# A change to a kernel

A Trainium2 kernel in raw Bass. Each change is traced through the code before it is run; then its result is given, and at the end why.

## The inputs

The reference program's inputs, by name, type and shape:

~~~text
L0_attn_x: float32 [2, 1024, 256]
L0_attn_Wq: float32 [256, 256]
L0_attn_Wk: float32 [256, 256]
L0_attn_Wv: float32 [256, 256]
L0_attn_Wp: float32 [256, 256]
L0_attn_bp: float32 [256]
L0_ffn_W_fc: float32 [1024, 256]
L0_ffn_W_proj: float32 [256, 1024]
L1_attn_wq_a: float32 [192, 256]
L1_attn_q_a_ln_w: float32 [192]
L1_attn_wq_b: float32 [3072, 192]
L1_attn_wkv_a: float32 [128, 256]
L1_attn_kv_a_ln_w: float32 [64]
L1_attn_wkv_b: float32 [4096, 64]
L1_attn_wo: float32 [256, 2048]
L1_ffn_w1: float32 [704, 256]
L1_ffn_w2: float32 [704, 256]
L1_ffn_w3: float32 [256, 704]
~~~

## The kernel

This version passes the check below. Parts that the changes do not touch are left out, as marked.

~~~python
import concourse.bass as bass
from concourse import mybir
from contextlib import ExitStack
F32 = mybir.dt.float32
F32R = mybir.dt.float32r
BF16 = mybir.dt.bfloat16
ALU = mybir.AluOpType
ACT = mybir.ActivationFunctionType
AX = mybir.AxisListType
P = 128
B, T, E = 2, 1024, 256
NT = T // P
KE = E // P
HALF = 512
NCH = T // HALF
QC = 256
NQC = T // QC
# ... lines 18 to 22 left out
TOK_B = TOK_G // 2
# ... lines 24 to 28 left out
QHEAD = NOPE + ROPE
# ... lines 30 to 39 left out
LAG = 4
# ... lines 41 to 48 left out
    def sem(self, name):
        s = self.ctx.enter_context(self.nc.semaphore(f"{self.tag}_{name}"))
        self.sems.append(s)
        return s
# ... lines 53 to 66 left out
        self.engines = engines
# ... lines 68 to 93 left out
def pe_transposes(e, banks, ident, units, ready, turned, high, low):
    lows = 0
    seen = []
    for u, (srcs, _, lo) in enumerate(units):
# ... lines 98 to 102 left out
        for k, s in enumerate(srcs):
# ... lines 104 to 108 left out
def act_high(e, banks, units, turned, high):
    for u, (srcs, hi, _) in enumerate(units):
# ... lines 111 to 113 left out
def dve_low(e, banks, units, high, low):
    for u, (srcs, hi, lo) in enumerate(units):
# ... lines 116 to 119 left out
        e.tensor_tensor(lo, banks[u % len(banks)][0:m, 0:n], hi[0:m].bitcast(F32), ALU.subtract).then_inc(low, 1)
# ... lines 121 to 129 left out
def accumulate(e, out, products):
    for n, (a, b) in enumerate(products):
# ... lines 132 to 159 left out
def weights0(nc, C, W, Wq, Wk, Wv, Wp, Wfc, Wproj):
    with Phase(nc, "w0") as ph:
# ... lines 162 to 165 left out
        NG = NH0 * E // GRP
# ... lines 167 to 202 left out
        with nc.Block() as block:
# ... lines 204 to 218 left out
            def _(e):
                link = chained(e, step)
                def ternary(src, dst, came, made):
# ... lines 222 to 230 left out
                    link(e.tensor_tensor(pos[:, :, :], pos[:, :, :], neg[:, :, :], ALU.subtract))
# ... lines 232 to 241 left out
def layer_norm_engines(ph, C, x, came, xn, xt_h, xt_l, banks):
# ... lines 243 to 246 left out
    S = {n: ph.sem(n) for n in ("ln_step", "var_ready", "std_ready", "xn_ready", "turned", "high", "low")}
# ... lines 248 to 251 left out
    def dve(e, link):
        for tt in range(NT):
# ... lines 254 to 256 left out
        for tt in range(NT):
# ... lines 258 to 263 left out
        for tt in range(NT):
            e.tensor_scalar(xn[:, tt, :], x[:, tt, :], mv[:, tt, 0:1], rstd[:, tt:tt + 1],
                            ALU.subtract, ALU.mult).then_inc(S["xn_ready"], 1)
# ... lines 267 to 274 left out
def project0(ph, C, W, b, x_in, xt_h, xt_l, x, qk_d, v_d, bias, bp):
# ... lines 276 to 339 left out
    def project_vector(e, n):
        kind, mt, c = jobs[n]
        if kind == "qk":
            e.wait_ge(high, n + 1)
            at = slice(c * HALF, (c + 1) * HALF)
            e.scalar_tensor_tensor(out=stage_l[:, mt, at], in0=banks[n % 2][:, :], scalar=factor(mt),
                                   in1=stage_h[:, mt, at].bitcast(F32), op0=ALU.mult,
                                   op1=ALU.subtract).then_inc(low, 1)
# ... lines 348 to 353 left out
def feed0(ph, C, W, before, b, xt_h, xt_l, x, bias, acc_d):
# ... lines 355 to 363 left out
        ph.sem(n) for n in ("up", "relu", "squared", "high", "low", "fourth", "joined"))
    down, sums, root, step, biased, added, out = (
        ph.sem(n) for n in ("down", "sums", "root", "step", "biased", "added", "out"))
# ... lines 367 to 389 left out
                e.wait_ge(sem, value)
            e.wait_ge(joined, n)
            for i in range(4):
                tt = 4 * c + i
                e.matmul(ssq[:, tt:tt + 1], total[:, c, i * P:(i + 1) * P], C.ones[:, 0:1],
                         start=True, stop=True).then_inc(sums, 1)
        for n in range(len(jobs)):
            if n < before.jobs:
                before.project_tensor(e, n)
            lift(n)
            if n == before.jobs:
                drop(0)
        drop(NCH - 1)
    def scalar(e):
        def round_h(n):
            c, m = jobs[n]
            e.wait_ge(squared, n + 1)
            e.activation(h_h[:, c, m, :], h[:, n % RING, :], ACT.Copy).then_inc(high, 1)
            if n >= RING:
                e.wait_ge(joined, n - RING + 1)
            e.activation(sq[:, n % RING, :], h[:, n % RING, :], ACT.Square).then_inc(fourth, 1)
        for n, (c, m) in enumerate(jobs):
            if n < before.jobs:
                before.project_scalar(e, n)
            e.wait_ge(up, n + 1)
            if n >= RING:
                e.wait_ge(squared, n - RING + 1)
            e.activation(r[:, n % RING, :], up_banks[n % 2][:, :], ACT.Relu).then_inc(relu, 1)
            if n >= 2:
                round_h(n - 2)
        for n in range(len(jobs) - 2, len(jobs)):
            round_h(n)
        e.wait_ge(step, 1)
        e.activation(rms[:, :], ms[:, :], ACT.Sqrt).then_inc(root, 1)
    def gpsimd(e):
        for n, (c, m) in enumerate(jobs):
            e.wait_ge(relu, n + 1)
            if n >= RING:
                e.wait_ge(high, n - RING + 1)
                e.wait_ge(low, n - RING + 1)
                e.wait_ge(fourth, n - RING + 1)
            e.tensor_tensor(h[:, n % RING, :], r[:, n % RING, :], r[:, n % RING, :], ALU.mult).then_inc(squared, 1)
    def vector(e):
        for tt in range(NT):
            e.tensor_tensor(x[:, tt, :], x[:, tt, :], bias[:, :], ALU.add).then_inc(biased, 1)
        def join(n):
            c, m = jobs[n]
            e.wait_ge(high, n + 1)
            e.tensor_tensor(h_l[:, c, m, :], h[:, n % RING, :], h_h[:, c, m, :].bitcast(F32),
                            ALU.subtract).then_inc(low, 1)
            e.wait_ge(fourth, n + 1)
            if m == 0:
                e.tensor_copy(total[:, c, :], sq[:, n % RING, :]).then_inc(joined, 1)
            else:
                e.wait_ge(joined, n)
                e.tensor_tensor(total[:, c, :], total[:, c, :], sq[:, n % RING, :], ALU.add).then_inc(joined, 1)
        for n in range(len(jobs) + 2):
            if n < before.jobs:
                before.project_vector(e, n)
            if n >= 2:
                join(n - 2)
        e.wait_ge(sums, NT)
        e.tensor_scalar(ms[:, :], ssq[:, 0:NT], 1.0 / HID0, RMS0_EPS, ALU.mult, ALU.add).then_inc(step, 1)
        e.wait_ge(root, 1)
        e.reciprocal(rms[:, :], rms[:, :]).then_inc(step, 1)
        e.wait_ge(step, 2)
        e.wait_ge(down, NT)
        e.wait_ge(biased, NT)
        for tt in range(NT):
            e.scalar_tensor_tensor(out=x[:, tt, :], in0=down_bank[tt][:, (tt % 2) * E:(tt % 2 + 1) * E],
                                   scalar=rms[:, tt:tt + 1], in1=x[:, tt, :],
                                   op0=ALU.mult, op1=ALU.add).then_inc(added, 1)
    def sync(e):
        acc = acc_d[b].rearrange("(t p) m -> p t m", p=P)
        for n in range(NT // 2):
            t = slice(2 * n, 2 * n + 2)
            e.wait_ge(added, 2 * n + 2)
            e.dma_start(acc[:, t, :], x[:, t, :]).then_inc(out, 16)
        e.wait_ge(out, 16 * (NT // 2))
    return Programs(tensor=tensor, scalar=scalar, gpsimd=gpsimd, vector=vector, sync=sync)
# ... lines 470 to 476 stand in the diff
        self.pieces = self.per_chunk - 1
        self.out_lag = LAG + 2 + self.pieces
        self.units = [self.n_units(i) for _, _, i in self.steps]
        self.UG = sum(self.units)
    def wide(self, t):
        return sum(self.steps[x % self.SG][2] >= 4 for x in range(t))
    @staticmethod
    def n_units(i):
        return (i + 4) // 4
    def unit0(self, t):
        return t // self.SG * self.UG + sum(self.units[:t % self.SG])
    def iterate(self, e, slot, tail):
        n_it = self.groups // 2
        for t in range(self.SI):
            slot(0, t, False, False)
        for n in range(1, n_it - 1):
            for t in range(self.SI):
                slot(n, t, True, False)
        for t in range(self.SI + tail):
            slot(n_it - 1, t, True, True)
def wait_place(e, core, n, t, later, ot_out):
    tt = t - core.out_lag
    if later and 0 <= tt < core.SI and (tt + 1) % core.per_chunk == 0 and core.steps[tt % core.SG][0] == 0:
        e.wait_ge(ot_out[tt // core.SG], n * 16)
class Soft:
    def __init__(self, ph, core):
        self.core = core
        self.p = ph.sb("p", [P, NPB, T])
        self.pt = ph.sb("pt", [P, 2, core.heads, NT, QC])
        self.nm = ph.sb("nm", [P, NST])
        self.part = ph.sb("part", [P, NST])
        self.halved = ph.sem("halved")
        self.l = ph.sb("l", [P, NST])
        self.rl = ph.sb("rl", [P, NST])
        self.scored = ph.sem("scored")
        self.maxed = ph.sem("maxed")
        self.exped = ph.sem("exped")
        self.recip = ph.sem("recip")
        self.gate = ph.sem("gate")
        self.normed = ph.sem("normed")
        self.turned = ph.sem("turned")
        self.ev_dve = ph.sem("ev_dve")
        self.ev_act = ph.sem("ev_act")
        self.pv = ph.sem("pv")
        self.o_out = ph.sem("o_out")
def softmax_dve(e, C, s, n, t, later):
    core = s.core
    S = n * core.SI + t
    evacuate(e, C, s, n, t, later, 0)
    if t < core.SI:
        c, hd, i = core.steps[t % core.SG]
        e.wait_ge(s.scored, S + 1)
        k = t % NST
        k0, k1 = i // 4 * HALF, (i + 1) * P
        so_far = -MASKED
        if k0:
            so_far = s.part[:, k:k + 1]
            e.tensor_reduce(so_far, C.score[t % 2][:, 0:k0], AX.X, ALU.min).then_inc(s.halved, 1)
            e.wait_ge(s.halved, n * core.wide(core.SI) + core.wide(t + 1))
        tail = C.score[t % 2][:, k0:k1]
        e.tensor_tensor_reduce(out=tail, in0=tail, in1=C.mask_a[:, HALF - (k1 - k0):HALF], scale=1.0,
                               scalar=so_far, op0=ALU.add, op1=ALU.min,
                               accum_out=s.nm[:, k:k + 1]).then_inc(s.maxed, 1)
    if (t >= 1 or later) and t - 1 < core.SI:
        k = (t - 1) % NST
        e.wait_ge(s.exped, S)
# ... lines 543 to 549 stand in the diff
    u0 = core.unit0(tt % core.SI) + (0 if tt >= 0 else -2 * core.UG)
    mine = s.ev_act if parity else s.ev_dve
    cc = tt // core.SG * NQC + c
    for w in range(core.n_units(i)):
        if (u0 + w) % 2 != parity:
            continue
        U = n * 2 * core.UG + u0 + w
        e.wait_ge(s.turned, U + 1)
        if later or cc >= 2:
            e.wait_ge(s.pv, n * 2 * NQC + cc - 1)
        k0, k1 = 4 * w, min(4 * w + 4, i + 1)
        dst = s.pt[:, c % 2, hd, k0:k1, (i % 2) * P:(i % 2 + 1) * P]
        src = C.turn[parity][:, 0:(k1 - k0) * P].rearrange("p (k q) -> p k q", q=P)
        if parity:
            e.activation(dst, src, ACT.Copy).then_inc(mine, 1)
        else:
            e.tensor_copy(dst, src).then_inc(mine, 1)
def softmax_act(e, C, s, n, t, later):
    core = s.core
    S = n * core.SI + t
    evacuate(e, C, s, n, t, later, 1)
    if t < core.SI:
        c, hd, i = core.steps[t % core.SG]
        k = t % NST
        e.wait_ge(s.maxed, S + 1)
        if later or t >= NPB:
            e.wait_ge(s.turned, turned_after(core, n, t - NPB))
        e.activation(s.p[:, t % NPB, 0:(i + 1) * P], C.score[t % 2][:, 0:(i + 1) * P], ACT.Exp,
                     scale=-1.0, bias=s.nm[:, k:k + 1], accum_out=s.l[:, k:k + 1]).then_inc(s.exped, 1)
def turned_after(core, n, t):
    tt = t % core.SI
    return n * 2 * core.UG + core.unit0(tt) + core.units[tt % core.SG] + (0 if t >= 0 else -2 * core.UG)
def softmax_pool(e, s, n, t):
    core = s.core
    c, hd, i = core.steps[t % core.SG]
    k = t % NST
    e.wait_ge(s.recip, n * core.SI + t + 1)
    e.sem_inc(s.gate, 1)
    e.tensor_scalar(s.p[:, t % NPB, 0:(i + 1) * P], s.p[:, t % NPB, 0:(i + 1) * P],
                    s.rl[:, k:k + 1], 1.0, ALU.mult, ALU.mult).then_inc(s.normed, 1)
def softmax_pe(e, C, s, n, t, later, score, value, width):
    core = s.core
    S = n * core.SI + t
    if t < core.SI:
        c, hd, i = core.steps[t % core.SG]
        if later or t >= 2:
            e.wait_ge(s.exped, S - 1)
        buf = C.score[t % 2]
        for k0 in range(0, (i + 1) * P, HALF):
            k1 = min(k0 + HALF, (i + 1) * P)
            products = score(t // core.SG, hd, i, k0, k1)
            for m, (a, bb) in enumerate(products):
                ins = e.matmul(buf[:, k0:k1], a, bb, start=m == 0, stop=m == len(products) - 1)
        ins.then_inc(s.scored, 1)
    if t >= LAG or later:
        tt = t - LAG
        if tt < core.SI:
            c, hd, i = core.steps[tt % core.SG]
            e.wait_ge(s.normed, S - LAG + 1)
            u0 = core.unit0(tt % core.SI) + (0 if tt >= 0 else -2 * core.UG)
            for w in range(core.n_units(i)):
                U = n * 2 * core.UG + u0 + w
                par = (u0 + w) % 2
                if later or u0 + w >= 2:
                    e.wait_ge(s.ev_act if par else s.ev_dve, n * core.UG + (u0 + w) // 2)
                k0, k1 = 4 * w, min(4 * w + 4, i + 1)
                for k in range(k0, k1):
                    ins = e.transpose(C.turn[par][:, (k - k0) * P:(k - k0 + 1) * P],
                                      s.p[:, tt % NPB, k * P:(k + 1) * P], C.ident[:, :])
                ins.then_inc(s.turned, 1)
    for j in range(core.pieces):
        tt = t - LAG - 2 - j
        if not ((tt >= 0 or later) and tt < core.SI and (tt + 1) % core.per_chunk == 0):
            continue
        c = core.steps[tt % core.SG][0]
        g = tt // core.SG
        cc = g * NQC + c
        out = C.out[cc % len(C.out)]
        if j == 0:
            U = core.unit0(tt % core.SI) + core.units[tt % core.SG] + (0 if tt >= 0 else -2 * core.UG)
            e.wait_ge(s.ev_dve, n * core.UG + (U + 1) // 2)
# ... lines 631 to 637 stand in the diff
            for hd in range(core.heads):
                ins = e.matmul(out[width * hd:width * (hd + 1), q0:QC], value(g, hd, k),
                               s.pt[:, c % 2, hd, k, q0:QC], start=k == 0, stop=k == n_k - 1)
            if k == n_k - 1:
                ins.then_inc(s.pv, 1)
def softmax_out(e, C, s, n, t, later, place):
    core = s.core
    tt = t - core.out_lag
    if (tt >= 0 or later) and tt < core.SI and (tt + 1) % core.per_chunk == 0:
        c = core.steps[tt % core.SG][0]
        g = tt // core.SG
        e.wait_ge(s.pv, n * 2 * NQC + g * NQC + c + 1)
        e.activation(place(n, g, c), C.out[(g * NQC + c) % len(C.out)][:, 0:QC], ACT.Copy).then_inc(s.o_out, 1)
SLOTS = G0 * 12
UNITS_A = [(hd, i, 0) for hd in range(G0) for i in range(4)]
UNITS_A += [(hd, i, w) for hd in range(G0) for i in range(4, NT) for w in range(2)]
UNITS_B = [(c, j, hd) for c in range(NCH) for j in range(4 * c + 4) for hd in range(G0)]
KEYS_B = len(UNITS_B) // G0
NPT = 3
A_END = (4 * G0, SLOTS)
M_CUT = {16: 0, 0: 1}
M_TURN = {19: 0, 3: 1}
M_OUT = {21: 0, 5: 1}
PV_AT = {(G0 * u + G0 + 2) % SLOTS: u for u in range(KEYS_B)}
O_OUT = {20: 0, 4: 1}
O_TURN = {24: 0, 8: 1}
INVERT = {26: 0, 10: 1}
O_BACK = {28: 0, 12: 1}
NORM = {30: 0, 14: 1}
def first_column(c, j):
    return max(0, j - 4 * c) * P
class When:
    def __init__(self, w, n=None):
        self.w, self.n = w, n
    def __add__(self, k):
        return When(self.w + k, self.n)
    def turns(self):
        return self.w // 3 + 1 if self.n is None else self.n + (self.w // 3 + 1)
    def of(self, per, plus):
        base = self.w * per + plus
        if self.n is None:
            return base
        assert base > 0
        return self.n * (3 * per) + base
def wait(e, sem, value):
    if not isinstance(value, int) or value > 0:
        e.wait_ge(sem, value)
def over_groups(e, iteration):
    iteration(When(-1))
    iteration(When(0))
    with e.Fori(0, (NG0 - 2) // 3) as n:
        for w in range(1, 4):
            iteration(When(w, n))
    iteration(When(NG0 - 1))
    iteration(When(NG0))
def attend0(nc, C, qk_d, v_d, ot_d, m_d):
    with Phase(nc, "a0") as ph:
        RM = 48
        raw = [ph.sb(f"raw_{n}", [P, H0, TOK_B]) for n in "qk"]
        ops = [[ph.sb(f"op_q{u}", [P, 2, T], F32R), ph.sb(f"op_k{u}", [P, G0, T], F32R)] for u in range(3)]
        v = [ph.sb(f"v{u}", [P, G0, NT, 32]) for u in range(3)]
        pt = ph.sb("pt", [P, NPT, G0, HALF])
        nmp = [ph.sb(f"nmp{c}", [P, G0, 4, c + 1]) for c in range(NCH)]
        nm = ph.sb("nm", [P, G0, 4])
        m_hl = ph.sb("m_hl", [P, 2, 2, 2, 4], F32R)
        mt = ph.sb("mt", [32, P], F32R)
        oraw = ph.sb("oraw", [P, NCH, HALF])
        rl = ph.sb("rl", [P, 4, G0])
        rle = ph.sb("rle", [P, 4, G0, 32])
        ot = ph.sb("ot", [P, NCH, HALF])
        landed = [ph.sem("q_landed"), ph.sem("k_landed")]
        v_landed = [ph.sem(f"v{u}_landed") for u in range(3)]
        cleared = ph.sem("cleared")
        v_cleared = ph.sem("v_cleared")
        padded_0 = ph.sem("padded_0")
        padded = ph.sem("padded")
        ordered = ph.sem("ordered")
        a_scored = ph.sem("a_scored")
        a_maxed = [ph.sem(f"a_maxed{i}") for i in range(3)]
        m_step = ph.sem("m_step")
# ... lines 718 to 730 left out
        normed = ph.sem("normed")
        ot_out = [ph.sem("ot_out0"), ph.sem("ot_out1")]
        a_banks, b_banks, pv_bank, side = C.banks[0:3], C.banks[3:6], C.banks[6], C.banks[7]
        def moves(g):
# ... lines 735 to 738 left out
            return [(m, raw[m][r, :, :].rearrange("p j t -> p t j"), dst.rearrange("p a (t j) -> p (a t) j", j=H0))
# ... lines 740 to 742 left out
        with nc.Block() as block:
            @block.sync
            def _(e):
                def load(g):
                    wait(e, ordered, 3 * g)
                    for m, parts in ((0, (0, 1, 0)), (1, (0, 0, 1))):
                        for blk in range(2):
                            for rep, part in enumerate(parts):
# ... lines 751 to 753 left out
                                e.dma_start(raw[m][r0:r0 + D0, :, :], src[:, :, at:at + TOK_B]).then_inc(landed[m], 16)
# ... lines 755 to 772 left out
                def store(g, c):
                    e.wait_ge(normed, 2 * g + c + 1)
                    e.dma_start(ot_d[g][:, c * HALF:(c + 1) * HALF], ot[:, c, :]).then_inc(ot_out[c], 16)
# ... lines 776 to 794 left out
            def _(e):
                e.memset(raw[0][:, :, :], 0.0).then_inc(cleared, 1)
                for u in range(3):
                    e.memset(v[u][:, :, :, :], 1.0).then_inc(v_cleared, 1)
                def reorder(g, moves):
                    wait(e, b_scored, (g - 2) * SLOTS)
                    for n, (m, src, dst) in enumerate(moves):
# ... lines 802 to 806 left out
                for n, dst in enumerate(pads(1) + pads(2)):
# ... lines 808 to 813 left out
            def _(e):
# ... lines 815 to 844 left out
                def turn_maxima(g, c):
                    e.wait_ge(m_cut, g.of(2, c + 1))
                    wait(e, normed, g.of(2, c - 2))
# ... lines 848 to 861 left out
                def turn_output(g, c):
                    e.wait_ge(o_out, g.of(2, c + 1))
                    if g.n is None and g.w == NG0 - 1:
                        e.wait_ge(normed, g.of(2, c))
# ... lines 866 to 900 left out
            def _(e):
# ... lines 902 to 908 left out
                def cut(g, c):
# ... lines 910 to 920 left out
                    e.tensor_tensor(m_hl[:, :, 1, :, :], src, m_hl[:, :, 0, :, :].bitcast(F32), ALU.subtract).then_inc(m_cut, 1)
# ... lines 922 to 926 left out
                def normalise(g, c):
                    e.wait_ge(turned_back, g.of(2, c + 1))
                    e.wait_ge(ot_out[c], g.of(16, 16))
                    e.tensor_tensor(ot[:, c, :], oraw[:, c, :], side[:, :], ALU.mult).then_inc(normed, 1)
# ... lines 931 to 944 left out
                e.memset(raw[1][:, :, :], 1.0).then_inc(cleared, 1)
# ... lines 946 to 952 left out
            def _(e):
# ... lines 954 to 964 left out
                def output(g, c):
                    e.wait_ge(pv, g.of(KEYS_B, (4, KEYS_B)[c]))
                    wait(e, normed, g.of(2, 2 * c - 1))
# ... lines 968 to 982 left out
def output0(ph, C, w_p, b, ot_d, acc_d, before):
    NG = H0 // G0
    x = ph.sb("x", [P, NT, E])
    ot = ph.sb("ot", [P, NG, T])
# ... lines 987 to 992 left out
    def load(e):
        heads = ot_d[b * NG:(b + 1) * NG].rearrange("g p t -> p g t")
        for n in range(NT // 2):
            t = slice(2 * n * P, (2 * n + 2) * P)
            e.dma_start(ot[:, :, t], heads[:, :, t]).then_inc(came[n], 16)
# ... lines 998 to 1004 left out
    def tensor(e):
        for sem, value in before:
            e.wait_ge(sem, value)
        for tt in range(NT):
            if tt % 2 == 0:
                e.wait_ge(came[tt // 2], 32)
            accumulate(e, places[tt], [(ot[:, g, tt * P:(tt + 1) * P], w_p[:, g, :]) for g in range(NG)]).then_inc(product, 1)
    def vector(e):
        for tt in range(NT):
# ... lines 1014 to 1020 left out
def weights1(ph, C, W, wq_a, wkv_a, w1, w2, w3):
# ... lines 1022 to 1064 left out
    def vector(e):
# ... lines 1066 to 1073 left out
        for m in range(3):
            link(e.tensor_scalar(neg[:, :], flat[m], -1.0, limit[:, m:m + 1], ALU.mult, ALU.is_gt))
            link(e.tensor_scalar(flat[m], flat[m], limit[:, m:m + 1], None, ALU.is_gt))
            link(e.tensor_tensor(flat[m], flat[m], neg[:, :], ALU.subtract))
# ... lines 1078 to 1094 left out
def fuse1(ph, C, W, before, q_ln, wq_b, wkv_b, wo, wf_d):
# ... lines 1096 to 1114 left out
    def load(e):
        e.dma_start(ln[:, 0:1], q_ln[0:P].rearrange("(p a) -> p a", a=1)).then_inc(came, 16)
        e.dma_start(ln[0:half, 1:2], q_ln[P:QL].rearrange("(p a) -> p a", a=1)).then_inc(came, 16)
        heads = wq_b.rearrange("(h r) l -> r h l", r=QHEAD)
        e.dma_start(nope[:, :, :], heads[0:NOPE, :, :]).then_inc(came, 16)
        for n, (hd, odd) in enumerate(((1, 0), (1, 1), (0, 0), (0, 1))):
            src = heads[NOPE + odd:QHEAD:2, hd:H1:2, :]
# ... lines 1122 to 1135 left out
    def tensor(e):
        for sem, value in before.psum_free:
            e.wait_ge(sem, value)
        e.wait_ge(came, 16 * 9)
        for g in range(NG1):
# ... lines 1141 to 1143 left out
            for k, m in enumerate(sizes):
# ... lines 1145 to 1158 left out
    def vector(e):
        e.wait_ge(came, 16 * 9)
        for g in range(NG1):
# ... lines 1162 to 1164 left out
            for k, m in enumerate(sizes):
                e.tensor_scalar(f[0:m, g % 2, k, :], C.banks[g % 2][0:m, 2 * P * k:2 * P * (k + 1)], ln[0:m, k:k + 1],
                                -SCALE1, ALU.mult, ALU.mult).then_inc(scaled, 1)
            for k, m in enumerate(sizes):
                e.wait_ge(high, 2 * g + k + 1)
                e.tensor_tensor(wf[0:m, g % 2, k, 1, :], f[0:m, g % 2, k, :], wf[0:m, g % 2, k, 0, :].bitcast(F32),
                                ALU.subtract).then_inc(low, 1)
    def scalar(e):
        for g in range(NG1):
            if g >= 2:
                e.wait_ge(stored[g % 2], 48 * (g // 2))
            for k, m in enumerate(sizes):
# ... lines 1177 to 1183 left out
def project1(ph, C, W, b, acc_d, cos, sin, kv_ln, x, xt_h, xt_l, ql_h, ql_l, keys, v):
# ... lines 1185 to 1197 left out
    inverted, pool_step, normed = (ph.sem(n) for n in ("inverted", "pool_step", "l_normed"))
# ... lines 1199 to 1217 left out
        for tt in range(NT):
# ... lines 1219 to 1225 left out
        for tt in range(NT):
            e.wait_ge(product, tt + 1)
            e.activation(lat[:, tt, :], banks[tt % 4][:, 0:LAT], ACT.Copy).then_inc(lat_out, 1)
        for tt in range(NT):
# ... lines 1230 to 1234 left out
    def vector(e):
        dve_ln(e, chained(e, rst))
        e.wait_ge(ssq, 2 * NT)
        for n, width in enumerate((QL, KL)):
# ... lines 1239 to 1241 left out
    def gpsimd(e):
# ... lines 1243 to 1248 left out
        for n, (a, w) in enumerate(((ev, ct), (od, st), (od, ct), (ev, st))):
            link(e.tensor_tensor(rot[:, n, :, :], a, w[:, :, :], ALU.mult))
        for k, at in ((kk[0], KL), (kk[1], 0)):
            link(e.tensor_tensor(k[:, :, at:at + R], rot[:, 0, :, :], rot[:, 1, :, :], ALU.subtract))
            link(e.tensor_tensor(k[:, :, at + R:at + 2 * R], rot[:, 2, :, :], rot[:, 3, :, :], ALU.add))
        e.wait_ge(inverted, 1)
        for tt in range(NT):
# ... lines 1256 to 1261 left out
        e.tensor_tensor(kk[1][:, :, KL:2 * KL], vs[:, :, :], weight, ALU.mult).then_inc(normed, 1)
    made = Programs(sync=sync, gpsimd=gpsimd, tensor=tensor, scalar=scalar, vector=vector)
    made.psum_free = [(lat_out, NT)]
    made.units, made.ready = units, [(normed, 1)] * len(units)
# ... lines 1266 to 1270 left out
        for sem, value in before.psum_free:
# ... lines 1272 to 1278 left out
def feed1(ph, C, W, before, b, xt_h, xt_l, x, acc_d):
# ... lines 1280 to 1284 left out
        ph.sem(n) for n in ("up", "gated", "hidden", "high", "low", "down", "added", "out"))
# ... lines 1286 to 1289 left out
        for sem, value in before.psum_free:
# ... lines 1291 to 1295 left out
            t = slice(c * HALF, (c + 1) * HALF)
            for j in range(2):
                w = [W.w12[:, k, (j * HT1 + m) * P:(j * HT1 + m + 1) * P] for k in range(KE)]
                ins = accumulate(e, up_banks[n % 2][j][:, :],
                                 [(w[k], xt[:, k, t]) for k in range(KE) for xt in (xt_h, xt_l)])
            ins.then_inc(up, 1)
        def drop(c):
            e.wait_ge(high, (c + 1) * HT1)
            e.wait_ge(low, (c + 1) * HT1)
            for i in range(4):
                tt = 4 * c + i
                q = slice(i * P, (i + 1) * P)
                accumulate(e, down_bank[tt][:, (tt % 2) * E:(tt % 2 + 1) * E],
                           [(hh[:, m, q], W.w3[:, m, :]) for m in range(HT1) for hh in (h_h, h_l)]).then_inc(down, 1)
        for n in range(len(jobs)):
            lift(n)
            if n >= HT1 and n % HT1 == 1:
                drop(n // HT1 - 1)
        drop(NCH - 1)
    def scalar(e):
        def round_h(n):
            c, m = jobs[n]
            e.wait_ge(hidden, n + 1)
            if c:
                e.wait_ge(down, 4)
            e.activation(h_h[:, m, :], h[:, n % RING, :], ACT.Copy).then_inc(high, 1)
        for n in range(len(jobs)):
            e.wait_ge(up, n + 1)
            if n >= RING:
                e.wait_ge(hidden, n - RING + 1)
            e.activation(gate[:, n % RING, :], up_banks[n % 2][0][:, :], ACT.Sigmoid).then_inc(gated, 1)
            if n >= 1:
                round_h(n - 1)
        round_h(len(jobs) - 1)
    def vector(e):
        def rest_h(n):
            c, m = jobs[n]
            e.wait_ge(high, n + 1)
            if c:
                e.wait_ge(down, 4)
            e.tensor_tensor(h_l[:, m, :], h[:, n % RING, :], h_h[:, m, :].bitcast(F32), ALU.subtract).then_inc(low, 1)
        for n in range(len(jobs)):
            e.wait_ge(gated, n + 1)
            if n >= RING:
                e.wait_ge(high, n - RING + 1)
                e.wait_ge(low, n - RING + 1)
            e.tensor_tensor(h[:, n % RING, :], up_banks[n % 2][1][:, :], gate[:, n % RING, :], ALU.mult).then_inc(hidden, 1)
            if n >= 1:
                rest_h(n - 1)
        rest_h(len(jobs) - 1)
        for tt in range(NT):
            e.wait_ge(down, tt + 1 if tt % 2 else tt + 2)
            e.tensor_tensor(x[:, tt, :], down_bank[tt][:, (tt % 2) * E:(tt % 2 + 1) * E], x[:, tt, :],
                            ALU.add).then_inc(added, 1)
    def sync(e):
        acc = acc_d[b].rearrange("(t p) m -> p t m", p=P)
        for n in range(NT // 2):
            t = slice(2 * n, 2 * n + 2)
            e.wait_ge(added, 2 * n + 2)
            e.dma_start(acc[:, t, :], x[:, t, :]).then_inc(out, 16)
        e.wait_ge(out, 16 * (NT // 2))
    made = Programs(tensor=tensor, scalar=scalar, vector=vector, sync=sync)
    made.psum_free = [(added, NT)]
    return made
PREP = 16
def attend1(nc, C, b, wf_d, rows_cos, rows_sin, ql_h, ql_l, keys, v, ot_d):
    core = Core(G1, NG1)
    assert core.SG == PREP
    with Phase(nc, "a1") as ph:
        s = Soft(ph, core)
        q = [[[ph.sb(f"q{u}{hd}{part}", [P, T], F32R) for part in "hl"] for hd in range(2)] for u in range(2)]
        wf = [ph.sb(f"wf{u}", [P, 3, 2 * P], F32R) for u in range(2)]
        raw, swap = ph.sb("raw", [P, T]), ph.sb("swap", [P, T])
        ct, st = ph.sb("ct", [P, T]), ph.sb("st", [P, T])
        ot = ph.sb("ot", [P, 2, T])
        tables = ph.sem("tables")
        wf_in, ot_out = [ph.sem("wf_in0"), ph.sem("wf_in1")], [ph.sem("ot_out0"), ph.sem("ot_out1")]
        lifted = ph.sem("lifted")
        raw_out = ph.sem("raw_out")
        swapped = ph.sem("swapped")
# ... lines 1376 to 1381 stand in the diff
            return C.banks[k % 4] if isinstance(g, int) and g == 0 else C.prep
        def prep_pe(e, g, u, k, later):
# ... lines 1384 to 1397 stand in the diff
            accumulate(e, place(g, k)[:, :], [
                (wf[u][:, a, m], x[:, kt, t])
                for a, kt, x in ((0, 0, ql_h), (0, 0, ql_l), (1, 0, ql_h), (2, 1, ql_h), (2, 1, ql_l))]).then_inc(lifted, 1)
        def wf_count(g, u):
            return (g - u) * 8 + 16
        def prep_act(e, g, u, k, later):
            if k < 2:
# ... lines 1405 to 1411 stand in the diff
                e.wait_ge(lifted, g * 4 + k + 1)
                t = slice((k - 2) * HALF, (k - 1) * HALF)
                for hd in range(2):
                    r = LAT_ROWS[hd]
                    e.activation(q[u][hd][0][r, t], place(g, k)[r, :], ACT.Copy).then_inc(qhi, 1)
            else:
                hd = k - 4
                r = PE_ROWS[hd]
                e.wait_ge(roped, g * 6 + 6)
                e.activation(q[u][hd][0][r, :], raw[r, :], ACT.Copy).then_inc(qhi, 1)
        def prep_dve(e, g, u, k):
            if k < 4:
                e.wait_ge(qhi, g * 6 + 2 * (k - 1))
                t = slice((k - 2) * HALF, (k - 1) * HALF)
                for hd in range(2):
                    r = LAT_ROWS[hd]
                    e.tensor_tensor(q[u][hd][1][r, t], place(g, k)[r, :], q[u][hd][0][r, t].bitcast(F32),
                                    ALU.subtract).then_inc(qlo, 1)
            else:
                hd = k - 4
# ... lines 1432 to 1438 stand in the diff
                e.wait_ge(swapped, (g + 1) * 64)
                e.tensor_tensor(swap[:, t], swap[:, t], st[:, t], ALU.mult).then_inc(roped, 1)
            elif k < 4:
                e.wait_ge(raw_out, g * 2 + 2)
                e.tensor_tensor(raw[:, t], raw[:, t], ct[:, t], ALU.mult).then_inc(roped, 1)
# ... lines 1444 to 1453 stand in the diff
            g = t // PREP
            return n * 2 + g + 1, (g + 1) % 2, at[t % PREP]
        with nc.Block() as block:
            @block.sync
            def _(e):
                def load(g, u, later):
                    if later:
                        e.wait_ge(lifted, (g - 1) * 4)
                    e.dma_start(wf[u][:, :, :].bitcast(F32), wf_d[g]).then_inc(wf_in[u], 16)
                def exchange(g):
                    e.wait_ge(raw_out, (g + 1) * 2)
                    for r in range(0, P, 64):
                        e.dma_start(swap[r:r + 32, :], raw[r + 32:r + 64, :]).then_inc(swapped, 16)
                        e.dma_start(swap[r + 32:r + 64, :], raw[r:r + 32, :]).then_inc(swapped, 16)
                def store(g, u):
                    e.wait_ge(s.o_out, (g + 1) * NQC)
                    e.dma_start(ot_d[b * NG1 + g], ot[:, u, :]).then_inc(ot_out[u], 16)
                load(0, 0, 0)
                e.dma_start(ct[:, :], rows_cos).then_inc(tables, 16)
                e.dma_start(st[:, :], rows_sin).then_inc(tables, 16)
                exchange(0)
                load(1, 1, 0)
                exchange(1)
                for n in range(1, NG1 // 2):
                    load(n * 2, 0, 1)
                    exchange(n * 2)
                    load(n * 2 + 1, 1, 1)
                    store(n * 2 - 2, 0)
                    exchange(n * 2 + 1)
                    store(n * 2 - 1, 1)
                for u in range(2):
                    store(NG1 - 2 + u, u)
                for u in range(2):
                    e.wait_ge(ot_out[u], 16 * (NG1 // 2))
            @block.tensor
            def _(e):
                def score(g, hd, i, k0, k1):
                    qh, ql = q[g][hd]
                    kh, kl = keys[hd]
                    a = slice(i * P, (i + 1) * P)
                    return [(qh[:, a], kh[:, k0:k1]), (ql[:, a], kh[:, k0:k1]), (qh[:, a], kl[:, k0:k1])]
                def value(g, hd, k):
                    return v[:, k, :]
                def slot(n, t, later, last):
# ... lines 1498 to 1504 stand in the diff
                        prep_pe(e, *nxt, True)
                for k in range(4):
                    prep_pe(e, 0, 0, k, False)
                core.iterate(e, slot, core.out_lag + 1)
            @block.vector
            def _(e):
                def slot(n, t, later, last):
                    softmax_dve(e, C, s, n, t, later)
                    nxt = next_pair(n, t, last, AT_DVE)
                    if nxt:
                        prep_dve(e, *nxt)
                for k in (2, 3):
                    prep_dve(e, 0, 0, k)
                e.wait_ge(tables, 32)
                for k in range(6):
                    rotate(e, 0, k)
                for k in (4, 5):
                    prep_dve(e, 0, 0, k)
                core.iterate(e, slot, core.out_lag + 1)
# ... lines 1524 to 1530 stand in the diff
                    softmax_act(e, C, s, n, t, later)
                    nxt = next_pair(n, t, last, AT_ACT)
                    if nxt:
                        prep_act(e, *nxt, True)
                for k in range(6):
                    prep_act(e, 0, 0, k, False)
                core.iterate(e, slot, core.out_lag + 1)
            @block.gpsimd
            def _(e):
                def slot(n, t, later, last):
                    if t < core.SI:
                        softmax_pool(e, s, n, t)
                    nxt = next_pair(n, t, last, AT_POOL)
# ... lines 1544 to 1549 stand in the diff
    with Phase(nc, "o1") as ph:
        x = ph.sb("x", [P, NT, E])
        ot = ph.sb("ot", [P, NG1, T])
        came = [ph.sem(f"came{i}") for i in range(NT)]
        product, added, out = (ph.sem(n) for n in ("product", "added", "out"))
        with nc.Block() as block:
            @block.sync
            def _(e):
                def pair(a, n):
                    return a[:, 2 * n:2 * n + 2, :]
                acc = acc_d[b].rearrange("(t p) m -> p t m", p=P)
                heads = ot_d[bass.ds(b * NG1, NG1)].rearrange("g p t -> p g t")
                for tt in range(NT):
                    t = slice(tt * P, (tt + 1) * P)
                    e.dma_start(ot[:, :, t], heads[:, :, t]).then_inc(came[tt], 16)
                    if tt % 2 == 0:
                        e.dma_start(pair(x, tt // 2), pair(acc, tt // 2)).then_inc(came[tt], 16)
                for n in range(NT // 2):
                    e.wait_ge(added, 2 * n + 2)
                    e.dma_start(pair(out_d[b].rearrange("(t p) m -> p t m", p=P), n), pair(x, n)).then_inc(out, 16)
                e.wait_ge(out, 16 * (NT // 2))
            @block.tensor
            def _(e):
                for tt in range(NT):
                    e.wait_ge(came[tt], 16 if tt % 2 else 32)
                    accumulate(e, C.banks[tt][:, 0:E],
                               [(ot[:, g, tt * P:(tt + 1) * P], W.wof[:, g, :]) for g in range(NG1)]).then_inc(product, 1)
            @block.vector
            def _(e):
                for tt in range(NT):
                    if tt % 2 == 0:
                        e.wait_ge(came[tt], 32)
                    e.wait_ge(product, tt + 1)
                    e.tensor_tensor(x[:, tt, :], C.banks[tt][:, 0:E], x[:, tt, :], ALU.add).then_inc(added, 1)
class Named:
    pass
def program(nc, x, Wq, Wk, Wv, Wp, bp, Wfc, Wproj, wq_a, q_ln, wq_b, wkv_a, kv_ln, wkv_b, wo, w1, w2, w3,
            cos, sin, rows_cos, rows_sin, out):
    qk_d = nc.dram_tensor("qk_d", (2, 2 * E, B * T), F32).ap()
    v_d = nc.dram_tensor("v_d", (B * T, E), F32).ap()
    ot_d = nc.dram_tensor("ot_d", (NG0, P, T), F32).ap()
    m_d = nc.dram_tensor("m_d", (32, P), F32).ap()
    ot1_d = nc.dram_tensor("ot1_d", (B * NG1, P, T), F32).ap()
    wf_d = nc.dram_tensor("wf_d", (NG1, P, 3, 2 * P), F32).ap()
    acc_d = nc.dram_tensor("acc_d", (B, T, E), F32).ap()
    x_in = x.rearrange("b (t p) e -> b p t e", p=P)
    with ExitStack() as ctx:
        def sb(name, shape, dt=F32):
            return ctx.enter_context(nc.sbuf_tensor(name, shape, dt))
        C = Named()
        psum = ctx.enter_context(nc.psum_tensor("psum", [P, 8, HALF], F32))
        C.banks = [psum[:, i, :] for i in range(8)]
        C.score = [psum[:, 2 * i:2 * i + 2, :].rearrange("p a c -> p (a c)") for i in range(2)]
        C.turn = [C.banks[4], C.banks[5]]
        C.prep = C.banks[7]
        C.out = [C.banks[6]]
        C.ident, C.ones = sb("ident", [P, P]), sb("ones", [P, P])
        C.ident_b, C.mask_b, C.mask_t = (sb(n, [P, P], BF16) for n in ("ident_b", "mask_b", "mask_t"))
        C.mask_a = sb("mask_a", [P, HALF])
        constants(nc, C)
        with ExitStack() as layer:
            def lsb(name, shape, dt=F32):
                return layer.enter_context(nc.sbuf_tensor(name, shape, dt))
            W = Named()
            W.p = lsb("w_p", [P, H0 // G0, E])
            with ExitStack() as dense:
                def dsb(name, shape, dt=F32):
                    return dense.enter_context(nc.sbuf_tensor(name, shape, dt))
                W.qk_h, W.qk_l = dsb("w_qk_h", [P, KE, 2 * E], F32R), dsb("w_qk_l", [P, KE, 2 * E], F32R)
                W.v_h, W.v_l = dsb("w_v_h", [P, KE, E], F32R), dsb("w_v_l", [P, KE, E], F32R)
                W.w1 = dsb("w_1", [P, KE, HID0], F32R)
                W.w2 = dsb("w_2", [P, NH0, E], F32R)
                weights0(nc, C, W, Wq, Wk, Wv, Wp, Wfc, Wproj)
                xb = dsb("xb", [P, NT, E])
                xt_h, xt_l = dsb("xt_h", [P, KE, T], F32R), dsb("xt_l", [P, KE, T], F32R)
                bias = dsb("bias", [P, E])
                with nc.Fori(0, B) as b:
                    with Phase(nc, "d0") as ph:
                        p = project0(ph.part("p0"), C, W, b, x_in, xt_h, xt_l, xb, qk_d, v_d, bias, bp)
                        run(nc, p, feed0(ph.part("f0"), C, W, p, b, xt_h, xt_l, xb, bias, acc_d))
# ... lines 1630 to 1682 left out
~~~

## The check

Each version is built for the chip and then run in the instruction-level simulator with its race detector on. The run must end, and the outputs must be finite and agree with the reference within bounds. A version can fail by a data race, a semaphore race, a deadlock, NaN or inf, wrong values, a read of memory that it has not written, or a refusal by the build. The simulator fills memory that was never written with NaN and refuses most reads of bytes that still belong to an earlier tile.

## Change 1, to the kernel above

~~~diff
--- before.py
+++ after.py
@@ -470,7 +470,8 @@
 class Core:
     def __init__(self, heads, groups):
         self.heads, self.groups = heads, groups
-        self.steps = [(c, hd, 2 * c + i) for c in range(NQC) for hd in range(heads) for i in range(2)]
+        self.order = (3, 0, 2, 1)
+        self.steps = [(k, hd, 2 * c + i) for k, c in enumerate(self.order) for hd in range(heads) for i in range(2)]
         self.SG = len(self.steps)
         self.SI = 2 * self.SG
         self.per_chunk = 2 * heads
@@ -543,7 +544,7 @@
         e.reciprocal(s.rl[:, k:k + 1], s.l[:, k:k + 1]).then_inc(s.recip, 1)
 def evacuate(e, C, s, n, t, later, parity):
     core = s.core
-    tt = t - LAG - 1
+    tt = t - LAG - (1 - parity)
     if (tt < 0 and not later) or tt >= core.SI:
         return
     c, hd, i = core.steps[tt % core.SG]
@@ -631,7 +632,7 @@
             e.wait_ge(s.ev_act, n * core.UG + U // 2)
             if later or cc >= len(C.out):
                 e.wait_ge(s.o_out, n * 2 * NQC + cc - len(C.out) + 1)
-        n_k = 2 * c + 2
+        n_k = 2 * core.order[c] + 2
         each = -(-n_k // core.pieces)
         for k in range(j * each, min((j + 1) * each, n_k)):
             q0 = P if k == n_k - 1 else 0
@@ -1376,6 +1377,7 @@
         roped = ph.sem("roped")
         qhi = ph.sem("qhi")
         qlo = ph.sem("qlo")
+        qrest = ph.sem("qrest")
         PE_ROWS = (slice(64, 128), slice(0, 64))
         LAT_ROWS = (slice(0, 64), slice(64, 128))
         def place(g, k):
@@ -1384,14 +1386,14 @@
             if k == 0:
                 e.wait_ge(wf_in[u], wf_count(g, u))
                 if later:
-                    e.wait_ge(qlo, g * 6)
+                    e.wait_ge(qlo, g * 4)
             elif not later:
                 pass
             elif k <= 2:
                 e.wait_ge(raw_out, g * 2 + k)
             else:
                 e.wait_ge(qhi, g * 6 + 2)
-                e.wait_ge(qlo, g * 6 + 2)
+                e.wait_ge(qlo, g * 4 + 2)
             c = k % 2
             m = slice(P, 2 * P) if k < 2 else slice(0, P)
             t = slice(c * HALF, (c + 1) * HALF)
@@ -1405,7 +1407,7 @@
                 e.wait_ge(lifted, g * 4 + k + 1)
                 if later and k == 0:
                     e.wait_ge(qhi, g * 6)
-                    e.wait_ge(qlo, g * 6)
+                    e.wait_ge(qrest, g * 2)
                 t = slice(k * HALF, (k + 1) * HALF)
                 e.activation(raw[:, t], place(g, k)[:, :], ACT.Copy).then_inc(raw_out, 1)
             elif k < 4:
@@ -1432,7 +1434,14 @@
                 r = PE_ROWS[hd]
                 e.wait_ge(qhi, g * 6 + 5 + hd)
                 e.tensor_tensor(q[u][hd][1][r, :], raw[r, :], q[u][hd][0][r, :].bitcast(F32),
-                                ALU.subtract).then_inc(qlo, 1)
+                                ALU.subtract).then_inc(qrest, 1)
+        def rest_pool(e, g, u, hd, done):
+            r = PE_ROWS[hd]
+            e.wait_ge(qhi, g * 6 + 5 + hd)
+            e.wait_ge(s.normed, done)
+            e.tensor_tensor(q[u][hd][1][r, :], raw[r, :], q[u][hd][0][r, :].bitcast(F32),
+                            ALU.subtract).then_inc(qrest, 1)
+            e.wait_ge(qrest, g * 2 + hd + 1)
         def rotate(e, g, k):
             t = slice((k % 2) * HALF, (k % 2 + 1) * HALF)
             if k < 2:
@@ -1444,10 +1453,11 @@
             else:
                 e.wait_ge(roped, g * 6 + k)
                 e.tensor_tensor(raw[:, t], raw[:, t], swap[:, t], ALU.add).then_inc(roped, 1)
-        AT_PE = {0: 0, 2: 1, 4: 2, 6: 3}
-        AT_ACT = {0: 0, 2: 1, 4: 2, 6: 3, 12: 4, 13: 5}
-        AT_DVE = {5: 2, 7: 3, 13: 4, 14: 5}
-        AT_POOL = {4: 0, 5: 1, 6: 2, 7: 3, 8: 4, 9: 5}
+        AT_PE = {2: 0, 4: 1, 6: 2, 8: 3}
+        AT_ACT = {2: 0, 4: 1, 6: 2, 8: 3, 12: 4, 13: 5}
+        AT_DVE = {7: 2, 9: 3}
+        AT_REST = {13: 0, 14: 1}
+        AT_POOL = {6: 0, 7: 1, 8: 2, 9: 3, 10: 4, 11: 5}
         def next_pair(n, t, last, at):
             if t >= core.SI or t % PREP not in at or (last and t >= PREP):
                 return None
@@ -1498,7 +1508,8 @@
                     if t < core.SI and t % PREP == 0:
                         g = t // PREP
                         e.wait_ge(qhi, (n * 2 + g + 1) * 6)
-                        e.wait_ge(qlo, (n * 2 + g + 1) * 6)
+                        e.wait_ge(qlo, (n * 2 + g + 1) * 4)
+                        e.wait_ge(qrest, (n * 2 + g + 1) * 2)
                     softmax_pe(e, C, s, n, t, later, score, value, KL)
                     nxt = next_pair(n, t, last, AT_PE)
                     if nxt:
@@ -1524,7 +1535,7 @@
             @block.scalar
             def _(e):
                 def place(n, g, c):
-                    return ot[:, g % 2, c * QC:(c + 1) * QC]
+                    return ot[:, g % 2, core.order[c] * QC:(core.order[c] + 1) * QC]
                 def slot(n, t, later, last):
                     wait_place(e, core, n, t, later, ot_out)
                     softmax_out(e, C, s, n, t, later, place)
@@ -1544,6 +1555,9 @@
                     if nxt:
                         g, _, k = nxt
                         rotate(e, g, k)
+                    nxt = next_pair(n, t, last, AT_REST)
+                    if nxt:
+                        rest_pool(e, *nxt, n * core.SI + t + 1)
                 e.wait_ge(tables, 32)
                 core.iterate(e, slot, 0)
 def output1(nc, C, W, b, ot_d, acc_d, out_d):
~~~

### Trace

1. Hunks in diff order.
 - `Core`: `order = (3, 0, 2, 1)`; `steps` holds position k in place of the chunk number, while i comes from the chunk.
 - `evacuate`: lag is t-4 for parity 1 (ACT), t-5 for parity 0 (DVE); touches `C.turn`, `pt`, `ev_*`.
 - `softmax_pe`: `n_k` uses `core.order[c]`.
 - `attend1`: new semaphore `qrest`.
 - `prep_pe`: `qlo` counts 4 per group.
 - `prep_act`: `raw` reuse waits `qrest`.
 - `prep_dve` k=4,5 increments `qrest`; new `rest_pool` on GpSimd writes `q[u][hd][1]`.
 - `AT_*` tables shift; `AT_REST` is new.
 - PE slot start waits `qlo`*4 and `qrest`*2.
 - `place` in scalar maps position to chunk.
 - GpSimd slot calls `rest_pool`.

2. Step list. `assert core.SG == PREP` gives 4·heads·2 = 16, so heads = 2, per_chunk = 4, pieces = 3, out_lag = 9, SI = 32. Query blocks i: positions 0-3 are 6,7,6,7; 4-7 are 0,1,0,1; 8-11 are 4,5,4,5; 12-15 are 2,3,2,3. Units: 2,2,2,2, 1,1,1,1, 2,2,2,2, 1,1,1,1; UG = 24, prefixes 8, 12, 20, 24. Every prefix is even, so the even and odd totals per chunk stay equal. `wide`, `unit0` and `turned_after` sum over `steps`, so they follow the new order.

3. Does any user of `steps[..][0]` still need the real chunk? `evacuate` uses c for `pt[:, c % 2]` and `cc`; both want time order, and PE reads `s.pt[:, c % 2, ...]` with the same position. `(i % 2)` is unaffected, since i = 2·chunk + bit. `wait_place` tests `== 0`, the first chunk stored in time, which is what guards `ot`. `n_k` and `place` need the chunk, and both go through `core.order`. `softmax_out` passes the position to `place`. For position 1 (chunk 0) n_k = 2, each = 1: j=0 does k=0 over the whole QC with `start`, j=1 does k=1 with q0 = P and increments `pv`, j=2 is empty. Position 0: n_k = 8, each = 3, `pv` at j=2. Position 3: n_k = 4, each = 2, `pv` at j=1. Each chunk increments `pv` exactly once, and no pt column is read that i did not fill.

4. ACT evacuation one slot earlier: a cycle? At slot t ACT waits `s.turned, U + 1` for step t-4, which PE makes in its own slot t after scoring t. That PE part waits `exped` S-1 (step t-2, ACT slot t-2), `normed` for t-4 (GpSimd slot t-4, needing `recip` from DVE slot t-3), and `ev_dve`/`ev_act` for unit U-2. A step has at most two units, so U-2 lies in step t-5 or earlier: ACT did it by slot t-1, DVE at the head of its slot t, before its wait on `scored`. DVE slot t needs only PE slot t-1 for that. No edge returns to ACT slot t.

5. `pt` reuse: the first step of chunk cc is 4cc, so ACT evacuates units of that chunk from slot 4cc+4 at the earliest, waiting `pv` ≥ cc-1. Chunk cc-2 ends at step 4cc-5; its pieces run in PE slots 4cc+1 to 4cc+3. PE reaches them before slot 4cc+4's transposes, so the wait is met. At n=1, t=1, tt = -3: cc = -4+3 = -1, wait 8-2 = 6, matching chunk 7 needing chunk 5.

6. `C.out`, one bank. Chunk cc's j=0 is PE slot 4cc+9; it waits `o_out` = cc, made by ACT's `softmax_out` at slot 4cc+8, first thing after `wait_place`. That waits for `pv` from PE slot 4cc+7 at the latest. Its `ev_act` comes at ACT slot 4cc+7 and `ev_dve` at DVE slot 4cc+8, both earlier. Closed.

7. Could the turn banks collide? `C.turn` is banks 4 and 5. Unit U is read only after the increment on its last transpose, and U+2 is written only after that reader's `ev` increment. ACT being early only shifts time. The Trainium skill's PSUM page keeps engines apart by bank and quadrant; ACT stays on bank 5 and DVE on bank 4, with these semaphores.

8. `qlo` totals: DVE gives 2 at k=2 and 2 at k=3, so 4 per group, g=0 included. `prep_pe` k=0 at `g * 4` covers the last DVE read of `C.prep`; that read followed `qhi`, so ACT's is covered too. k=3 waits 4g+2 and 6g+2, the two readers of k=2's result. Before the first score, PE waits qhi 6, qlo 4, qrest 2, so banks 0-3 are finished with.

9. `qrest` has two incrementing engines. DVE makes 1 and 2 for g=0; GpSimd makes 2g+1 and 2g+2 afterwards. Can GpSimd's first one come before DVE's? `rest_pool` g=1 waits qhi 11. ACT makes that after its `prep_act` k=0, which waits `e.wait_ge(qrest, g * 2)` = 2. So DVE's pair precedes it. Within GpSimd, the closing `e.wait_ge(qrest, g * 2 + hd + 1)` serialises the pair. No wait is met by the wrong increment.

10. Data of `rest_pool`. `raw` final values come from rotates k=4,5 on GpSimd; ACT waits roped 6g+6 before `qhi` 6g+5, so the wait also proves all Q7 cores finished, the hazard the Trainium skill's GPSIMD page warns of. `q[u][hd][0][r]` is ACT's write at that qhi count. The overwritten `q[u][hd][1]` was last read by scores of group g-2; PE issued `prep_pe` for g after those, ACT waited `lifted`, and TensorE matmuls complete in order. PE reads the new rows after `qrest` 2(g+1). ACT overwrites `raw` for g+1 after `qrest` (g+1)·2. Rows 64-127 and 0-63 are disjoint from DVE's `LAT_ROWS`.

11. Legality: all three operands are in SBUF on the same partitions, none in PSUM; `subtract` on GpSimd is elementwise. The F32R output has the same bitcast form as DVE's version. `*nxt` supplies g, u, hd and `n * core.SI + t + 1` is `done`; `softmax_pool` in the same slot has just issued that `normed` increment.

12. Schedule of the shifted prep. PE/ACT k=0 slot 2, k=1 slot 4, k=2 slot 6, k=3 slot 8; DVE k=2 slot 7, k=3 slot 9. PE slot 8 waits qlo 4g+2 from DVE slot 7, which needs qhi from ACT slot 6: earlier. DVE slot 9 needs ACT slot 8. GpSimd slot 6 waits `swapped`, fed by raw_out from ACT slots 2 and 4. Rotate k=5 is in GpSimd slot 11, behind `recip` of step 11 in DVE slot 12; ACT slot 12 waits for it after its exp, and DVE slot 12 needs only exped of step 11. GpSimd slot 13 needs ACT slot 12, slot 14 needs ACT slot 13, and slot 16 of PE follows. No cycle.

13. Sync queue: `store(0, 0)` needs o_out 4, ACT slot 24; `exchange(3)` needs n=1 slots 2 and 4; `store(1, 1)` needs o_out 8, n=1 slot 8; `load(4)` then serves slot 18. `load(3, 1)` was issued before. Waits in `wait_place` at n=1 slots 12 and 28 come after both stores. In the last iteration `t >= PREP` gives no prep, and rest slots 13, 14 are below 16. The ACT tail reaches slot SI+9, past the last evacuation.

14. Rings: `p` reuse still waits `turned_after`. For `rl`, DVE's `scored` of t follows PE's `normed` wait for t-5. NST and NPB are defined in lines left out; their uses did not move.

15. Weighing: no fault was followed to a failure. The riskiest new access is GpSimd's write of `q[u][hd][1]` and read of `raw`; it is closed by `e.wait_ge(qhi, g * 6 + 5 + hd)` before it, and by PE's `e.wait_ge(qrest, (n * 2 + g + 1) * 2)` and ACT's `e.wait_ge(qrest, g * 2)` after. What remains is a builder objection to an F32R output on GpSimd, which nothing printed supports. The forecast is a pass.

Verdict before the run: it passes the check (chance of passing: 89 in 100).

### Result

The version passed the check. It also gave the right result on a Trainium2 chip.

## Why change 1 passed

A near version failed with a data race:

~~~text
RaceCondition: Single-core race (core 0)
WRITE(a1_raw) without proper synchronization with prior op READ(a1_raw) that updates a1_swapped to 80, but this WRITE only waited on a1_swapped >= 64 since its last clear or decrement (15 increments before that are not counted). The prior op is SDMA packets on HWDGE queue of SP (qSPDynamicHW) engines 0,1,2,3,4,5,6,7,8,9,10,11,12,13,14,15 (#319 on engine 0).
[cut]
~~~

From that version to this one (the hunks that bear on the fault; 7 others are left out):

~~~diff
--- before.py
+++ after.py
@@ -1453,9 +1454,9 @@
                 e.wait_ge(roped, g * 6 + k)
                 e.tensor_tensor(raw[:, t], raw[:, t], swap[:, t], ALU.add).then_inc(roped, 1)
-        AT_PE = {2: 0, 4: 1, 6: 2, 12: 3}
-        AT_ACT = {2: 0, 4: 1, 6: 2, 12: 3, 13: 4, 14: 5}
-        AT_DVE = {7: 2, 13: 3}
-        AT_REST = {14: 0, 15: 1}
-        AT_POOL = {6: 2, 7: 3, 8: 0, 9: 1, 10: 4, 11: 5}
+        AT_PE = {2: 0, 4: 1, 6: 2, 8: 3}
+        AT_ACT = {2: 0, 4: 1, 6: 2, 8: 3, 12: 4, 13: 5}
+        AT_DVE = {7: 2, 9: 3}
+        AT_REST = {13: 0, 14: 1}
+        AT_POOL = {6: 0, 7: 1, 8: 2, 9: 3, 10: 4, 11: 5}
         def next_pair(n, t, last, at):
             if t >= core.SI or t % PREP not in at or (last and t >= PREP):
~~~

The easiest place to break is the in-place write of `raw` on GpSimd while SP's DMAs still read it. For k = 2 and 3, `rotate` waits only `e.wait_ge(raw_out, g * 2 + 2)`, then writes `raw[:, t]`. That same count releases `exchange(g)`, whose four DMAs read `raw`. Nothing in those k values waits for the DMAs.

The protection is `e.wait_ge(swapped, (g + 1) * 64)` in k = 0 and 1. It covers the later writes because `AT_POOL = {6: 0, 7: 1, 8: 2, 9: 3, 10: 4, 11: 5}` puts those values first on the same queue. Full completion counts prove the DMAs finished, as the Trainium skill's DMA page states.

The near version had `{6: 2, 7: 3, 8: 0, 9: 1, ...}`, so the multiplication into `raw` came before any wait for that group's exchange. Its message fits g = 1: four DMAs of 16 take `a1_swapped` from 64 to 128, the first making 80, while the write had seen only 64. The message does not name the writer; it is likely `rotate(1, 2)` or `rotate(1, 3)`. The other slot tables in the hunk shown do not move the wait for `swapped` and play no part in this message; the seven hunks left out are not printed here. The original kernel also ran k = 0 and 1 first.

The near version on a chip: not run.

The trace in hindsight. The decisive place was only brushed: step 12's "GpSimd slot 6 waits `swapped`" is the protecting order, but the step used it for deadlock, and step 10's account of `raw` omits SP's DMA reads. Step 15 ranked `rest_pool` riskiest instead.

Step 12 is false in "DVE slot 12 needs only exped of step 11": before the reciprocal it also waits `e.wait_ge(s.scored, S + 1)` for step 12. PE slot 12 supplies that after exped of step 10, so no cycle arises.

Step 14 leans on left-out NST and NPB. The result settles the doubt about an F32R output on GpSimd: the build accepts it. The `qrest` ordering in step 9 recounts correctly (qhi 11, qrest 2).

To carry over. When a change reorders the slots of a helper, list which of its steps hold the DMA-completion wait, and check that each in-place write to the DMA's source still comes after that wait on its queue.
